# Peeling the first two batches out of the VectorE and TensorE loops of the layernorm and QKV projection stage

A Trainium2 kernel in raw Bass, reviewed for correctness before it was run.

## The reference

~~~python
import numpy as np
import jax
import jax.numpy as jnp
def _softmax(x, axis=-1):
    return jax.nn.softmax(x, axis=axis)
def _gelu(x):
    return jax.nn.gelu(x, approximate=True)
def _silu(x):
    return jax.nn.silu(x)
def _sigmoid(x):
    return jax.nn.sigmoid(x)
def _layernorm(x, axis=-1, eps=1e-05):
    m = jnp.mean(x, axis=axis, keepdims=True)
    v = jnp.var(x, axis=axis, keepdims=True)
    return (x - m) / jnp.sqrt(v + eps)
def _scatter_add(tgt, idx, src, axis=0):
    return tgt.at[idx].add(src)
def _segment_sum(src, seg, n):
    return jax.ops.segment_sum(src, seg, n)
kernel_name = 'mk_seq_preln_d1_jaxref_r8_72a439'
def setup_inputs(seed: int=0):
    np.random.seed(seed)
    _w = jnp.asarray
    def _L0_attn_setup():
        import jax, jax.numpy as jnp
        import numpy as np
        B, N, D = (4, 512, 128)
        H, F = (16, 128)
        HD = D // H
        key = jax.random.key(seed)
        k1, k2, k3, k4, k5 = jax.random.split(key, 5)
        x = jax.random.normal(k1, (B, N, D), dtype=jnp.float32)
        W_qkv = jax.random.normal(k2, (3 * D, D), dtype=jnp.float32) * np.sqrt(2.0 / D)
        proj = jax.random.normal(k3, (H, HD, F), dtype=jnp.float32) / np.sqrt(HD)
        W_out = jax.random.normal(k4, (D, D), dtype=jnp.float32) * np.sqrt(2.0 / D)
        b_out = jnp.zeros((D,), dtype=jnp.float32)
        return {'x': x, 'W_qkv': W_qkv, 'proj': proj, 'W_out': W_out, 'b_out': b_out}
    _L0_attn_in = _L0_attn_setup()
    def _L0_ffn_setup():
        import jax, jax.numpy as jnp
        import numpy as np
        EMBED_DIM = 128
        HIDDEN_DIM = 512
        NUM_EXPERTS = 8
        TOP_K = 2
        key = jax.random.key(seed)
        ks = jax.random.split(key, 4)
        std1 = float(np.sqrt(2.0 / EMBED_DIM))
        std2 = float(np.sqrt(2.0 / HIDDEN_DIM))
        x = jax.random.normal(ks[0], (1, 256, EMBED_DIM), dtype=jnp.float32)
        w_router = jax.random.normal(ks[1], (EMBED_DIM, NUM_EXPERTS), dtype=jnp.float32) * 0.02
        w1 = jax.random.normal(ks[2], (NUM_EXPERTS, EMBED_DIM, HIDDEN_DIM), dtype=jnp.float32) * std1
        b1 = jnp.zeros((NUM_EXPERTS, HIDDEN_DIM), dtype=jnp.float32)
        w2 = jax.random.normal(ks[3], (NUM_EXPERTS, HIDDEN_DIM, EMBED_DIM), dtype=jnp.float32) * std2
        b2 = jnp.zeros((NUM_EXPERTS, EMBED_DIM), dtype=jnp.float32)
        return {'x': x, 'w_router': w_router, 'w1': w1, 'b1': b1, 'w2': w2, 'b2': b2}
    _L0_ffn_in = _L0_ffn_setup()
    _d = {'L0_attn_x': _L0_attn_in['x'], 'L0_attn_W_qkv': _L0_attn_in['W_qkv'], 'L0_attn_proj': _L0_attn_in['proj'], 'L0_attn_W_out': _L0_attn_in['W_out'], 'L0_attn_b_out': _L0_attn_in['b_out'], 'L0_ffn_w_router': _L0_ffn_in['w_router'], 'L0_ffn_w1': _L0_ffn_in['w1'], 'L0_ffn_b1': _L0_ffn_in['b1'], 'L0_ffn_w2': _L0_ffn_in['w2'], 'L0_ffn_b2': _L0_ffn_in['b2']}
    _x0 = _d['L0_attn_x']
    _d['L0_attn_x'] = jax.random.normal(jax.random.fold_in(jax.random.key(seed), 1), (8, 256, 128), dtype=_x0.dtype)
    del _x0
    return _d
def reference(L0_attn_x, L0_attn_W_qkv, L0_attn_proj, L0_attn_W_out, L0_attn_b_out, L0_ffn_w_router, L0_ffn_w1, L0_ffn_b1, L0_ffn_w2, L0_ffn_b2):
    def _L0_attn_ref(x, W_qkv, proj, W_out, b_out):
        import jax, jax.numpy as jnp
        import numpy as np
        B, N, D = (4, 512, 128)
        H, F = (16, 128)
        HD = D // H
        b, n, d = x.shape
        qkv = x @ W_qkv.T
        q, k, v = jnp.split(qkv, 3, axis=-1)
        reshp = lambda t: t.reshape(b, n, H, HD).transpose(0, 2, 1, 3)
        q, k, v = (reshp(q), reshp(k), reshp(v))
        q_p = jax.nn.elu(jnp.einsum('bhnd,hdf->bhnf', q, proj)) + 1.0
        k_p = jax.nn.elu(jnp.einsum('bhnd,hdf->bhnf', k, proj)) + 1.0
        kv = jnp.einsum('bhnf,bhnd->bhfd', k_p, v)
        attn = jnp.einsum('bhnf,bhfd->bhnd', q_p, kv)
        k_sum = k_p.sum(axis=2)
        z = 1.0 / (jnp.einsum('bhnf,bhf->bhn', q_p, k_sum) + 1e-08)
        attn = attn * z[..., None]
        attn = attn.transpose(0, 2, 1, 3).reshape(b, n, d)
        return attn @ W_out.T + b_out
    def _L0_ffn_ref(x, w_router, w1, b1, w2, b2):
        import jax, jax.numpy as jnp
        import numpy as np
        EMBED_DIM = 128
        HIDDEN_DIM = 512
        NUM_EXPERTS = 8
        TOP_K = 2
        orig_shape = x.shape
        xf = x.reshape(-1, EMBED_DIM)
        logits = xf @ w_router
        probs = jax.nn.softmax(logits, axis=-1)
        topk_w, topk_idx = jax.lax.top_k(probs, TOP_K)
        mask = jax.nn.one_hot(topk_idx, NUM_EXPERTS, dtype=xf.dtype)
        weights = jnp.sum(topk_w[..., None] * mask, axis=1)
        h = jnp.einsum('te,ieh->tih', xf, w1) + b1
        h = jax.nn.gelu(h)
        out = jnp.einsum('tih,ihe->tie', h, w2) + b2
        out = jnp.sum(out * weights[..., None], axis=1)
        return out.reshape(orig_shape)
    x = L0_attn_x
    x = x + _L0_attn_ref(_layernorm(x, axis=-1), L0_attn_W_qkv, L0_attn_proj, L0_attn_W_out, L0_attn_b_out)
    x = x + _L0_ffn_ref(_layernorm(x, axis=-1), L0_ffn_w_router, L0_ffn_w1, L0_ffn_b1, L0_ffn_w2, L0_ffn_b2)
    return x
_drawn_inputs = setup_inputs
def setup_inputs(seed=0):
    import zlib
    import numpy as np
    out = dict(_drawn_inputs(seed))
    spreads = {'L0_attn_b_out': (0.0, 0.1), 'L0_ffn_b1': (0.0, 0.377), 'L0_ffn_b2': (0.0, 0.378)}
    factors = {}
    for name, (base, spread) in spreads.items():
        noise = np.random.default_rng([zlib.crc32(name.encode()), seed]).standard_normal(out[name].shape)
        drawn = base * np.exp(spread * noise) if base else spread * noise
        out[name] = jnp.asarray(drawn.astype(out[name].dtype))
    for name, factor in factors.items():
        out[name] = (out[name] * factor).astype(out[name].dtype)
    return out
~~~

## The kernel before

This version passed the check below.

~~~python
from contextlib import ExitStack
import concourse.bass as bass
from concourse import mybir
F32 = mybir.dt.float32
F32R = mybir.dt.float32r
U32 = mybir.dt.uint32
ALU = mybir.AluOpType
ACT = mybir.ActivationFunctionType
AX = mybir.AxisListType
P = 128
D = 128
B, N = 8, 256
T = B * N // P
TPB = N // P
H, HD, F = 16, 8, 128
G = 4
HG = H // G
KS = 97
U = 16
RING = 4
FR = 8
VW = HD + 1
E, HID = 8, 512
C = HID // P
GT = 512
NG = T * P // GT
EPS = 1e-5
def build(nc, x, wqkvT, proj3, woT, bout, wr, w1, b1, w2, b2, ident, expert_no, pick, out):
    with ExitStack() as ctx:
        def sb(name, shape, dt=F32):
            return ctx.enter_context(nc.sbuf_tensor(name, shape, dt))
        def ps(name, shape):
            return ctx.enter_context(nc.psum_tensor(name, shape, F32))
        def sem(name):
            return ctx.enter_context(nc.semaphore(name))
        ident_s = sb("ident_s", [P, P])
        wqkvT_s = sb("wqkvT_s", [D, 3 * D])
        woT_s = sb("woT_s", [D, D])
        bout_s = sb("bout_s", [1, D])
        ones_row = sb("ones_row", [1, P])
        proj_raw = sb("proj_raw", [96, H * F])
        proj_st = sb("proj_st", [KS, H * F], F32R)
        wr_s = sb("wr_s", [D, E])
        w1_s = sb("w1_s", [D, E, HID])
        w2_s = sb("w2_s", [P, E, C, D])
        b1_s = sb("b1_s", [P, E, C])
        b2_s = sb("b2_s", [E, D])
        expert_no_s = sb("expert_no_s", [P, E])
        pick_s = sb("pick_s", [E, E, P])
        half_neg = sb("half_neg", [P, 2])
        x_all = sb("x_all", [P, T, D])
        xn = sb("xn", [P, 2, TPB, D])
        stats = sb("stats", [P, 2, TPB, 6])
        mv = sb("mv", [P, 2, TPB, 2])
        rstd = sb("rstd", [P, 2, TPB])
        xnT = sb("xnT", [D, 2, N])
        qk_hi = sb("qk_hi", [D, 2, T * P], F32R)
        qk_lo = sb("qk_lo", [D, 2, T * P], F32R)
        v_ext = sb("v_ext", [P, T, H, VW])
        stack = sb("stack", [KS, 2, G, 2, N], F32R)
        exps = sb("exps", [P, RING, 512])
        feats = sb("feats", [P, FR, 512])
        kv = sb("kv", [F, 2, H * VW])
        rden = sb("rden", [P, TPB * H])
        attn = sb("attn", [P, TPB, D])
        attnT = sb("attnT", [D, N])
        x1 = sb("x1", [P, T, D])
        xn2 = sb("xn2", [P, TPB, D])
        xn2T = sb("xn2T", [D, T * P])
        lmax = sb("lmax", [P, T])
        lexp = sb("lexp", [P, T, E])
        lsum = sb("lsum", [P, T])
        probs = sb("probs", [P, T, E])
        top8 = sb("top8", [P, T, 8])
        topi = sb("topi", [P, T, 8], U32)
        topf = sb("topf", [P, T, 2])
        chosen = sb("chosen", [P, 2, T, E])
        gate = sb("gate", [P, T, E])
        gateT = sb("gateT", [E, T * P])
        gel = sb("gel", [P, 4, GT])
        gs = sb("gs", [P, 4, GT])
        yT = sb("yT", [D, GT])
        res = sb("res", [P, GT // P, D])
        feat_ps = ps("feat_ps", [P, RING, 512])
        ta_ps = ps("ta_ps", [P, 2, 256])
        qk_ps = ps("qk_ps", [P, 512])
        kv_ps = ps("kv_ps", [P, 512])
        at_ps = ps("at_ps", [P, 512])
        kv_p = kv_ps[:, 0:H * VW]
        y_p = qk_ps[:, 0:TPB * D]
        consts_in = sem("consts_in")
        projw_in = sem("projw_in")
        ffw_in = sem("ffw_in")
        x_in = sem("x_in")
        set_up = sem("set_up")
        proj_split = sem("proj_split")
        ln_stats = sem("ln_stats")
        ln_mv = sem("ln_mv")
        ln_veps = sem("ln_veps")
        ln_rstd = sem("ln_rstd")
        ln_xn = sem("ln_xn")
        xnT_ps = sem("xnT_ps")
        xnT_sb = sem("xnT_sb")
        qk_mm = sem("qk_mm")
        v_mm = sem("v_mm")
        hi_done = sem("hi_done")
        lo_done = sem("lo_done")
        v_done = sem("v_done")
        stack_in = [sem("stack_in_even"), sem("stack_in_odd")]
        feat_mm = sem("feat_mm")
        exp_done = sem("exp_done")
        feat_done = sem("feat_done")
        feat_used = sem("feat_used")
        kv_sb = sem("kv_sb")
        den_done = sem("den_done")
        rden_done = sem("rden_done")
        attn_done = sem("attn_done")
        attnT_ps = sem("attnT_ps")
        attnT_sb = sem("attnT_sb")
        y_mm = sem("y_mm")
        x1_done = sem("x1_done")
        l2_stats = sem("l2_stats")
        l2_mv = sem("l2_mv")
        l2_veps = sem("l2_veps")
        l2_rstd = sem("l2_rstd")
        l2_xn = sem("l2_xn")
        xn2T_ps = sem("xn2T_ps")
        xn2T_sb = sem("xn2T_sb")
        logit_mm = sem("logit_mm")
        route = sem("route")
        lexp_done = sem("lexp_done")
        gateT_ps = sem("gateT_ps")
        gateT_sb = sem("gateT_sb")
        hid_mm = sem("hid_mm")
        gelu_done = sem("gelu_done")
        wb_mm = sem("wb_mm")
        gs_done = sem("gs_done")
        ex_mm = sem("ex_mm")
        yT_sb = sem("yT_sb")
        back_ps = sem("back_ps")
        res_done = sem("res_done")
        stored = sem("stored")
        dve_met, pool_met, sp_met = sem("dve_met"), sem("pool_met"), sem("sp_met")
        lg_all = qk_ps[:, 0:T * E].rearrange("p (t e) -> p t e", e=E)
        block = ctx.enter_context(nc.Block())
        @block.sync
        def _(sp):
            xt = x.rearrange("(t p) d -> p t d", p=P)
            sp.dma_start(x_all[:, 0:4, :], xt[:, 0:4, :]).then_inc(x_in, 16)
            sp.dma_start(ident_s[:], ident).then_inc(consts_in, 16)
            sp.dma_start(wqkvT_s[:], wqkvT).then_inc(consts_in, 16)
            sp.dma_start(woT_s[:], woT).then_inc(consts_in, 16)
            sp.dma_start(bout_s[:], bout).then_inc(consts_in, 16)
            sp.dma_start(proj_raw[:], proj3).then_inc(projw_in, 16)
            sp.dma_start(x_all[:, 4:T, :], xt[:, 4:T, :]).then_inc(x_in, 16)
            sp.dma_start(wr_s[:], wr).then_inc(consts_in, 16)
            sp.dma_start(expert_no_s[:], expert_no).then_inc(consts_in, 16)
            sp.dma_start(pick_s[:], pick).then_inc(consts_in, 16)
            sp.dma_start(w1_s[:], w1.rearrange("e d h -> d e h")).then_inc(ffw_in, 16)
            sp.dma_start(w2_s[:], w2.rearrange("e (c p) d -> p e c d", p=P)).then_inc(ffw_in, 16)
            sp.dma_start(b1_s[:], b1).then_inc(ffw_in, 16)
            sp.dma_start(b2_s[:], b2).then_inc(ffw_in, 16)
            hi_v = qk_hi[:].bitcast(F32).rearrange("p s (b n) -> p s b n", n=N)
            lo_v = qk_lo[:].bitcast(F32).rearrange("p s (b n) -> p s b n", n=N)
            st = stack[:].bitcast(F32)
            def stack_batch(b, k):
                for g in range(G):
                    rows = slice(32 * g, 32 * g + 32)
                    for at, src in ((0, hi_v), (32, lo_v), (64, hi_v)):
                        sp.dma_start(st[at:at + 32, k, g, :, :], src[rows, :, b, :]).then_inc(stack_in[k], 16)
            for b in range(2):
                sp.wait_ge(hi_done, b + 1)
                sp.wait_ge(lo_done, b + 1)
                stack_batch(b, b)
            with sp.Fori(1, B // 2) as i:
                for k in range(2):
                    sp.wait_ge(feat_mm, i * (2 * U) + (k - 1) * U)
                    sp.sem_inc(sp_met)
                    sp.wait_ge(hi_done, i * 2 + (k + 1))
                    sp.sem_inc(sp_met)
                    sp.wait_ge(lo_done, i * 2 + (k + 1))
                    sp.sem_inc(sp_met)
                    hv = qk_hi[:].bitcast(F32).rearrange("p s (i k n) -> p s i k n", n=N, k=2)
                    lv = qk_lo[:].bitcast(F32).rearrange("p s (i k n) -> p s i k n", n=N, k=2)
                    for g in range(G):
                        rows = slice(32 * g, 32 * g + 32)
                        for at, src in ((0, hv), (32, lv), (64, hv)):
                            sp.dma_start(st[at:at + 32, k, g, :, :], src[rows, :, i, k, :]).then_inc(stack_in[k], 16)
            ot = out.rearrange("(g t p) d -> g p t d", p=P, t=GT // P)
            for g in range(NG):
                sp.wait_ge(res_done, g + 1)
                sp.dma_start(ot[g], res[:]).then_inc(stored, 16)
                sp.wait_ge(stored, 16 * (g + 1))
        @block.gpsimd
        def _(pool):
            pool.memset(ones_row[:], 1.0).then_inc(set_up, 1)
            pool.memset(half_neg[:], -0.5).then_inc(set_up, 1)
            pool.memset(v_ext[:, :, :, HD:VW], 1.0).then_inc(set_up, 1)
            pool.wait_ge(set_up, 5)
            def rstd_of(b, k, m_sem, v_sem, r_sem):
                pool.wait_ge(m_sem, b * 2 + 2)
                pool.sem_inc(pool_met)
                pool.tensor_scalar(rstd[:, k, :], mv[:, k, :, 1], EPS, None, ALU.add).then_inc(v_sem, 1)
                pool.wait_ge(v_sem, b + 1)
                pool.tensor_tensor(rstd[:, k, :], rstd[:, k, :], half_neg[:], ALU.pow).then_inc(r_sem, 1)
            with pool.Fori(0, B // 2) as i:
                for k in range(2):
                    rstd_of(i * 2 + k, k, ln_mv, ln_veps, ln_rstd)
            with pool.Fori(0, B // 2) as i:
                for k in range(2):
                    rstd_of(i * 2 + k, k, l2_mv, l2_veps, l2_rstd)
        def batches(eng, body):
            body(0, 0, 0, True, False)
            with eng.Fori(0, B // 2 - 1) as i:
                body(i * 2 + 1, 1, i, True, True)
                body(i * 2 + 2, 0, i + 1, True, True)
            body(B - 1, 1, B // 2 - 1, True, True)
            body(B, 0, B // 2, False, True)
        x_v = x_all[:].rearrange("p (i k) d -> p i (k d)", k=2)
        x1_v = x1[:].rearrange("p (i k) d -> p i (k d)", k=2)
        xn2T_v = xn2T[:].rearrange("p (b n) -> p b n", n=N)
        def at(view, b):
            return view[:, b, :]
        @block.vector
        def _(dve):
            dve.memset(stack[96:97, :, :, :, :].bitcast(F32), 1.0).then_inc(set_up, 1)
            dve.memset(proj_st[96:97, :].bitcast(F32), 1.0).then_inc(set_up, 1)
            dve.wait_ge(projw_in, 16)
            dve.tensor_copy(proj_st[0:96, :], proj_raw[:]).then_inc(proj_split, 1)
            dve.wait_ge(proj_split, 1)
            dve.tensor_tensor(proj_st[64:96, :], proj_raw[64:96, :], proj_st[64:96, :].bitcast(F32),
                              ALU.subtract).then_inc(proj_split, 1)
            xs = x_all[:].rearrange("p (i k j) d -> p i k j d", k=2, j=TPB)
            hi_s = qk_hi[:].rearrange("p s (i k n) -> p s i k n", k=2, n=N)
            lo_s = qk_lo[:].rearrange("p s (i k n) -> p s i k n", k=2, n=N)
            def lo_part(b, i, k):
                dve.wait_ge(hi_done, b + 1)
                dve.tensor_tensor(lo_s[:, :, i, k, :], qk_ps[:].rearrange("p (s n) -> p s n", s=2),
                                  hi_s[:, :, i, k, :].bitcast(F32), ALU.subtract).then_inc(lo_done, 1)
            dve.wait_ge(x_in, 32)
            with dve.Fori(0, B // 2) as i:
                for k in range(2):
                    b = i * 2 + k
                    for j in range(TPB):
                        dve.bn_stats(stats[:, k, j, :], xs[:, i, k, j, :]).then_inc(ln_stats, 1)
                    for j in range(TPB):
                        dve.wait_ge(ln_stats, b * 2 + (j + 1))
                        dve.sem_inc(dve_met)
                        dve.bn_aggr(mv[:, k, j, :], stats[:, k, j, :]).then_inc(ln_mv, 1)
                    dve.wait_ge(ln_rstd, b + 1)
                    dve.wait_ge(xnT_ps, b)
                    for j in range(TPB):
                        dve.tensor_scalar(xn[:, k, j, :], xs[:, i, k, j, :], mv[:, k, j, 0:1], rstd[:, k, j:j + 1],
                                          ALU.subtract, ALU.mult).then_inc(ln_xn, 1)
                    lo_part(b, i, k)
            def body(b, k, r, units, tail):
                for u in range(U if units else 0):
                    dve.wait_ge(exp_done, b * U + (u + 1))
                    if not (isinstance(b, int) and b * U + u < FR):
                        dve.wait_ge(feat_used, b * U + (u + 1 - FR))
                    dve.scalar_tensor_tensor(out=feats[:, u % FR, :], in0=exps[:, u % RING, :], scalar=1.0,
                                             in1=feat_ps[:, u % RING, :], op0=ALU.min, op1=ALU.max
                                             ).then_inc(feat_done, 1)
                    if tail:
                        piece(b, k, u)
                if not units:
                    for u in range(U):
                        piece(b, k, u)
            def piece(b, k, u):
                kp = 1 - k
                ap = at_ps[:, 0:TPB * H * VW].rearrange("p (t v) -> p t v", v=VW)
                if u == 5:
                    dve.wait_ge(feat_used, b * U)
                    dve.tensor_scalar(rden[:], ap[:, :, HD], 1e-8, None, ALU.add).then_inc(den_done, 1)
                    dve.wait_ge(den_done, b)
                    dve.reciprocal(rden[:], rden[:]).then_inc(rden_done, 1)
                    dve.wait_ge(rden_done, b)
                    dve.tensor_tensor(attn[:].rearrange("p j (h d) -> p (j h) d", d=HD), ap[:, :, 0:HD],
                                      rden[:].rearrange("p (t o) -> p t o", o=1).to_broadcast((P, TPB * H, HD)),
                                      ALU.mult).then_inc(attn_done, 1)
                if u == 9:
                    dve.wait_ge(y_mm, b)
                    dve.tensor_tensor(at(x1_v, b - 1), y_p, at(x_v, b - 1), ALU.add).then_inc(x1_done, 1)
                    dve.wait_ge(x1_done, b)
                    dve.sem_inc(dve_met)
                    xv = at(x1_v, b - 1).rearrange("p (j d) -> p j d", j=TPB)
                    for j in range(TPB):
                        dve.bn_stats(stats[:, k, j, :], xv[:, j, :]).then_inc(l2_stats, 1)
                if u == 10:
                    for j in range(TPB):
                        dve.wait_ge(l2_stats, b * 2 + (j - 1))
                        dve.sem_inc(dve_met)
                        dve.bn_aggr(mv[:, kp, j, :], stats[:, k, j, :]).then_inc(l2_mv, 1)
                if u == 12:
                    dve.wait_ge(l2_rstd, b)
                    xv = at(x1_v, b - 1).rearrange("p (j d) -> p j d", j=TPB)
                    for j in range(TPB):
                        dve.tensor_scalar(xn2[:, j, :], xv[:, j, :], mv[:, kp, j, 0:1], rstd[:, kp, j:j + 1],
                                          ALU.subtract, ALU.mult).then_inc(l2_xn, 1)
            batches(dve, body)
            dve.wait_ge(logit_mm, T)
            step = 0
            def link(ins):
                nonlocal step
                step += 1
                ins.then_inc(route, 1)
                dve.wait_ge(route, step)
            link(dve.tensor_reduce(lmax[:], lg_all, AX.X, ALU.max))
            bc = lambda t: t.rearrange("p (t o) -> p t o", o=1).to_broadcast((P, T, E))
            link(dve.tensor_tensor(lexp[:], lg_all, bc(lmax[:]), ALU.subtract))
            dve.wait_ge(lexp_done, 1)
            link(dve.tensor_reduce(lsum[:], lexp[:], AX.X, ALU.add))
            link(dve.reciprocal(lsum[:], lsum[:]))
            link(dve.tensor_tensor(probs[:], lexp[:], bc(lsum[:]), ALU.mult))
            for t in range(T):
                ins = dve.max(top8[:, t, :], probs[:, t, :])
            link(ins)
            for t in range(T):
                ins = dve.max_index(topi[:, t, :], top8[:, t, :], probs[:, t, :])
            link(ins)
            link(dve.tensor_copy(topf[:], topi[:, :, 0:2]))
            en = expert_no_s[:].rearrange("p (o e) -> p o e", o=1).to_broadcast((P, T, E))
            for r in range(2):
                link(dve.tensor_tensor(chosen[:, r, :, :], en,
                                       topf[:, :, r:r + 1].to_broadcast((P, T, E)), ALU.is_equal))
            link(dve.tensor_tensor(chosen[:, 0, :, :], chosen[:, 0, :, :], chosen[:, 1, :, :], ALU.add))
            link(dve.tensor_tensor(gate[:], probs[:], chosen[:, 0, :, :], ALU.mult))
            dve.wait_ge(ffw_in, 64)
            for g in range(NG):
                n = g * E
                for e in range(E):
                    for c in range(C):
                        m = (n + e) * C + c
                        dve.wait_ge(gelu_done, m + 1)
                        dve.wait_ge(wb_mm, n + e + 1)
                        if m >= 4:
                            dve.wait_ge(ex_mm, m - 3)
                        dve.tensor_tensor(gs[:, c, :], gel[:, c, :], at_ps[:], ALU.mult).then_inc(gs_done, 1)
                dve.wait_ge(back_ps, g + 1)
                if g:
                    dve.wait_ge(stored, 16 * g)
                dve.tensor_tensor(res[:].rearrange("p t d -> p (t d)"), kv_ps[:],
                                  x1[:, 4 * g:4 * g + 4, :].rearrange("p t d -> p (t d)"),
                                  ALU.add).then_inc(res_done, 1)
        @block.scalar
        def _(act):
            hi_s = qk_hi[:].rearrange("p s (i k n) -> p s i k n", k=2, n=N)
            v_s = v_ext[:].rearrange("p (i k j) h v -> p i k (j h) v", k=2, j=TPB)
            with act.Fori(0, B // 2) as i:
                for k in range(2):
                    b = i * 2 + k
                    act.wait_ge(xnT_ps, b + 1)
                    act.copy(xnT[:, k, :], ta_ps[:, 0, :]).then_inc(xnT_sb, 1)
                    act.wait_ge(qk_mm, b + 1)
                    act.copy(hi_s[:, :, i, k, :], qk_ps[:].rearrange("p (s n) -> p s n", s=2)).then_inc(hi_done, 1)
                    act.wait_ge(v_mm, b + 1)
                    act.copy(v_s[:, i, k, :, 0:HD],
                             ta_ps[:, 0, :].rearrange("p (t d) -> p t d", d=HD)).then_inc(v_done, 1)
            def body(b, k, r, units, tail):
                for u in range(U if units else 0):
                    if u == 12:
                        act.wait_ge(feat_used, b * U + 8)
                        act.copy(kv[:, k, :], kv_p).then_inc(kv_sb, 1)
                    act.wait_ge(feat_mm, b * U + (u + 1))
                    act.activation(exps[:, u % RING, :], feat_ps[:, u % RING, :], ACT.Exp,
                                   bias=-1.0).then_inc(exp_done, 1)
                    if tail:
                        piece(b, k, u)
                if not units:
                    for u in range(U):
                        piece(b, k, u)
            def piece(b, k, u):
                if u == 9:
                    act.wait_ge(attnT_ps, b)
                    act.copy(attnT[:], ta_ps[:, 1, :]).then_inc(attnT_sb, 1)
                if u == 15:
                    act.wait_ge(xn2T_ps, b)
                    act.copy(at(xn2T_v, b - 1), ta_ps[:, 1, :]).then_inc(xn2T_sb, 1)
            batches(act, body)
            act.wait_ge(route, 2)
            act.activation(lexp[:], lexp[:], ACT.Exp).then_inc(lexp_done, 1)
            act.wait_ge(ffw_in, 64)
            for g in range(NG):
                act.wait_ge(gateT_ps, g + 1)
                act.copy(gateT[:, g * GT:(g + 1) * GT], ta_ps[0:E, :, :].rearrange("p a n -> p (a n)")
                         ).then_inc(gateT_sb, 1)
            for g in range(NG):
                for e in range(E):
                    for c in range(C):
                        m = (g * E + e) * C + c
                        act.wait_ge(hid_mm, m + 1)
                        if m >= 4:
                            act.wait_ge(gs_done, m - 3)
                        act.activation(gel[:, c, :], feat_ps[:, c, :], ACT.Gelu_apprx_tanh,
                                       bias=b1_s[:, e, c:c + 1]).then_inc(gelu_done, 1)
                act.wait_ge(ex_mm, (g + 1) * E * C)
                act.copy(yT[:], qk_ps[:]).then_inc(yT_sb, 1)
        @block.tensor
        def _(pe):
            pe.wait_ge(consts_in, 16 * 7)
            pe.wait_ge(set_up, 5)
            with pe.Fori(0, B // 2) as i:
                for k in range(2):
                    b = i * 2 + k
                    pe.wait_ge(ln_xn, b * 2 + 2)
                    pe.wait_ge(v_done, b)
                    for j in range(TPB):
                        mm = pe.transpose(ta_ps[:, 0, j * P:(j + 1) * P], xn[:, k, j, :], ident_s[:])
                    mm.then_inc(xnT_ps, 1)
                    pe.wait_ge(xnT_sb, b + 1)
                    pe.wait_ge(lo_done, b)
                    for s in range(2):
                        mm = pe.matmul(qk_ps[:, s * N:(s + 1) * N], wqkvT_s[:, s * D:(s + 1) * D], xnT[:, k, :],
                                       start=True, stop=True)
                    mm.then_inc(qk_mm, 1)
                    for j in range(TPB):
                        mm = pe.matmul(ta_ps[:, 0, j * P:(j + 1) * P], xnT[:, k, j * P:(j + 1) * P],
                                       wqkvT_s[:, 2 * D:3 * D], start=True, stop=True)
                    mm.then_inc(v_mm, 1)
            pe.wait_ge(proj_split, 2)
            v_t = v_ext[:].rearrange("p (b j) h v -> p b (j h v)", j=TPB)
            def feature(b, k, u):
                slot = u % RING
                if u < 8:
                    g, j = u // 2, u % 2
                    mm = pe.matmul(feat_ps[:, slot, :], stack[:, k, g, 1, j * P:(j + 1) * P],
                                   proj_st[:, g * 512:(g + 1) * 512], start=True, stop=True)
                else:
                    for h in (2 * (u - 8), 2 * (u - 8) + 1):
                        mm = pe.matmul(feat_ps[:, slot, (h % 2) * N:(h % 2 + 1) * N],
                                       proj_st[:, h * F:(h + 1) * F], stack[:, k, h // HG, 0, :],
                                       start=True, stop=True)
                mm.then_inc(feat_mm, 1)
            def kv_group(b, k, g):
                for h in range(HG * g, HG * g + HG):
                    for j in range(TPB):
                        f = feats[:, (2 * g + j) % FR, (h % HG) * F:(h % HG + 1) * F]
                        v0 = (j * H + h) * VW
                        mm = pe.matmul(kv_ps[:, h * VW:(h + 1) * VW], f, v_t[:, b, v0:v0 + VW],
                                       start=(j == 0), stop=(j == TPB - 1))
                mm.then_inc(feat_used, 2)
            def attn_unit(k, m):
                for h in (2 * m, 2 * m + 1):
                    for j in range(TPB):
                        f = feats[:, (8 + m) % FR, (h % 2) * N + j * P:(h % 2) * N + (j + 1) * P]
                        o = (j * H + h) * VW
                        mm = pe.matmul(at_ps[:, o:o + VW], f, kv[:, k, h * VW:(h + 1) * VW], start=True, stop=True)
                mm.then_inc(feat_used, 1)
            def body(b, k, r, units, tail):
                if units:
                    pe.wait_ge(stack_in[k], r * (12 * 16) + 12 * 16)
                for u in range(U):
                    if units:
                        if not (isinstance(b, int) and b * U + u < RING):
                            pe.wait_ge(feat_done, b * U + (u + 1 - RING))
                        feature(b, k, u)
                        if u in (5, 7, 9, 11):
                            g = (u - 5) // 2
                            pe.wait_ge(feat_done, b * U + (2 * g + 2))
                            kv_group(b, k, g)
                        if u >= 12:
                            if u == 12:
                                pe.wait_ge(kv_sb, b + 1)
                                if not (isinstance(b, int) and b == 0):
                                    pe.wait_ge(attn_done, b)
                            pe.wait_ge(feat_done, b * U + (u - 3))
                            attn_unit(k, u - 12)
                    if tail and u < 4:
                        pe.wait_ge(feat_done, b * U + (u - 3))
                        attn_unit(1 - k, u + 4)
                    if tail and u == 8:
                        pe.wait_ge(attn_done, b)
                        if not (isinstance(b, int) and b == 1):
                            pe.wait_ge(xn2T_sb, b - 1)
                        for j in range(TPB):
                            mm = pe.transpose(ta_ps[:, 1, j * P:(j + 1) * P], attn[:, j, :], ident_s[:])
                        mm.then_inc(attnT_ps, 1)
                    if tail and u == 11:
                        pe.wait_ge(attnT_sb, b)
                        for j in range(TPB):
                            yo = qk_ps[:, j * D:(j + 1) * D]
                            pe.matmul(yo, attnT[:, j * P:(j + 1) * P], woT_s[:], start=True, stop=False)
                            mm = pe.matmul(yo, ones_row[:], bout_s[:], start=False, stop=True)
                        mm.then_inc(y_mm, 1)
                    if tail and u == 15:
                        pe.wait_ge(l2_xn, b * 2)
                        for j in range(TPB):
                            mm = pe.transpose(ta_ps[:, 1, j * P:(j + 1) * P], xn2[:, j, :], ident_s[:])
                        mm.then_inc(xn2T_ps, 1)
            batches(pe, body)
            pe.wait_ge(xn2T_sb, B)
            for t in range(T):
                mm = pe.matmul(qk_ps[:, t * E:(t + 1) * E], xn2T[:, t * P:(t + 1) * P], wr_s[:], start=True, stop=True)
                mm.then_inc(logit_mm, 1)
            pe.wait_ge(route, 12)
            for g in range(NG):
                if g:
                    pe.wait_ge(gateT_sb, g)
                for t in range(4):
                    mm = pe.transpose(ta_ps[0:E, t // 2, (t % 2) * P:(t % 2 + 1) * P], gate[:, 4 * g + t, :], ident_s[:])
                mm.then_inc(gateT_ps, 1)
            pe.wait_ge(gateT_sb, NG)
            pe.wait_ge(ffw_in, 64)
            def up(m):
                g, e, c = m // (E * C), m // C % E, m % C
                if m >= 4:
                    pe.wait_ge(gelu_done, m - 3)
                pe.matmul(feat_ps[:, c, :], w1_s[:, e, c * P:(c + 1) * P], xn2T[:, g * GT:(g + 1) * GT],
                          start=True, stop=True).then_inc(hid_mm, 1)
            def down(m):
                g, e, c = m // (E * C), m // C % E, m % C
                if m % (E * C) == 0:
                    if g:
                        pe.wait_ge(yT_sb, g)
                    pe.matmul(qk_ps[:], b2_s[:], gateT[:, g * GT:(g + 1) * GT], start=True, stop=False)
                if c == 0:
                    if m:
                        pe.wait_ge(gs_done, m)
                    pe.matmul(at_ps[:], pick_s[:, e, :], gateT[:, g * GT:(g + 1) * GT], start=True,
                              stop=True).then_inc(wb_mm, 1)
                pe.wait_ge(gs_done, m + 1)
                pe.matmul(qk_ps[:], w2_s[:, e, c, :], gs[:, c, :], start=False,
                          stop=(m % (E * C) == E * C - 1)).then_inc(ex_mm, 1)
            M = NG * E * C
            for m in range(M + 4):
                if m < M:
                    up(m)
                if m >= 4:
                    down(m - 4)
                    if (m - 3) % (E * C) == 0:
                        g = (m - 3) // (E * C) - 1
                        pe.wait_ge(yT_sb, g + 1)
                        if g:
                            pe.wait_ge(res_done, g)
                        for t in range(4):
                            mm = pe.transpose(kv_ps[:, t * P:(t + 1) * P], yT[:, t * P:(t + 1) * P], ident_s[:])
                        mm.then_inc(back_ps, 1)
_OUT = (B, N, D)
def kernel(L0_attn_x, L0_attn_W_qkv, L0_attn_proj, L0_attn_W_out, L0_attn_b_out, L0_ffn_w_router,
           L0_ffn_w1, L0_ffn_b1, L0_ffn_w2, L0_ffn_b2):
    import numpy as np
    import concourse.bacc as bacc
    from concourse.bass_utils import run_bass_kernel_spmd
    proj = np.asarray(L0_attn_proj)
    proj3 = np.zeros((3, HG, HD, G, HG, F), proj.dtype)
    for j in range(HG):
        proj3[:, j, :, :, j, :] = proj.reshape(G, HG, HD, F)[:, j].transpose(1, 0, 2)
    pick = np.zeros((E, E, P), np.float32)
    for e in range(E):
        pick[e, e, :] = 1.0
    arrays = {
        "x": np.asarray(L0_attn_x).reshape(T * P, D),
        "wqkvT": np.asarray(L0_attn_W_qkv).T,
        "proj3": proj3.reshape(96, H * F),
        "woT": np.asarray(L0_attn_W_out).T,
        "bout": np.asarray(L0_attn_b_out).reshape(1, D),
        "wr": np.asarray(L0_ffn_w_router),
        "w1": np.asarray(L0_ffn_w1),
        "b1": np.asarray(L0_ffn_b1).reshape(E, C, P).transpose(2, 0, 1),
        "w2": np.asarray(L0_ffn_w2),
        "b2": np.asarray(L0_ffn_b2),
        "ident": np.eye(P, dtype=np.float32),
        "expert_no": np.tile(np.arange(E, dtype=np.float32), (P, 1)),
        "pick": pick,
    }
    arrays = {k: np.ascontiguousarray(v) for k, v in arrays.items()}
    nc = bacc.Bacc("TRN2", target_bir_lowering=False, num_devices=1)
    args = [nc.dram_tensor(k, v.shape, mybir.dt.from_np(v.dtype), kind="ExternalInput").ap() for k, v in arrays.items()]
    out = nc.dram_tensor("out", (T * P, D), F32, kind="ExternalOutput").ap()
    build(nc, *args, out)
    r = run_bass_kernel_spmd(nc, [arrays], core_ids=[0])
    return r.results[0]["out"].reshape(B, N, D)
~~~

## The change

The first-layernorm loop on VectorE and the transpose-and-project loop on TensorE become functions, `norm` and `project`. A helper, `pairs`, emits batches 0 and 1 as straight-line code and batches 2 to 7 in a `Fori(1, B // 2)` loop. With the batch number known at build time, batch 0 can omit its waits for a value of zero, and the first two batches need no register arithmetic. ScalarE and GpSimd keep their four-trip loops, since every engine still handles the same eight batches in the same order.

~~~diff
--- before.py
+++ after.py
@@ -208,8 +208,16 @@
                     rstd_of(i * 2 + k, k, ln_mv, ln_veps, ln_rstd)
             with pool.Fori(0, B // 2) as i:
                 for k in range(2):
                     rstd_of(i * 2 + k, k, l2_mv, l2_veps, l2_rstd)
+        def is_first(b):
+            return isinstance(b, int) and b == 0
+        def pairs(eng, body):
+            body(0, 0, 0)
+            body(1, 0, 1)
+            with eng.Fori(1, B // 2) as i:
+                body(i * 2, i, 0)
+                body(i * 2 + 1, i, 1)
         def batches(eng, body):
             body(0, 0, 0, True, False)
             with eng.Fori(0, B // 2 - 1) as i:
                 body(i * 2 + 1, 1, i, True, True)
@@ -237,23 +245,23 @@
                 dve.wait_ge(hi_done, b + 1)
                 dve.tensor_tensor(lo_s[:, :, i, k, :], qk_ps[:].rearrange("p (s n) -> p s n", s=2),
                                   hi_s[:, :, i, k, :].bitcast(F32), ALU.subtract).then_inc(lo_done, 1)
             dve.wait_ge(x_in, 32)
-            with dve.Fori(0, B // 2) as i:
-                for k in range(2):
-                    b = i * 2 + k
-                    for j in range(TPB):
-                        dve.bn_stats(stats[:, k, j, :], xs[:, i, k, j, :]).then_inc(ln_stats, 1)
-                    for j in range(TPB):
-                        dve.wait_ge(ln_stats, b * 2 + (j + 1))
-                        dve.sem_inc(dve_met)
-                        dve.bn_aggr(mv[:, k, j, :], stats[:, k, j, :]).then_inc(ln_mv, 1)
-                    dve.wait_ge(ln_rstd, b + 1)
+            def norm(b, i, k):
+                for j in range(TPB):
+                    dve.bn_stats(stats[:, k, j, :], xs[:, i, k, j, :]).then_inc(ln_stats, 1)
+                for j in range(TPB):
+                    dve.wait_ge(ln_stats, b * 2 + (j + 1))
+                    dve.sem_inc(dve_met)
+                    dve.bn_aggr(mv[:, k, j, :], stats[:, k, j, :]).then_inc(ln_mv, 1)
+                dve.wait_ge(ln_rstd, b + 1)
+                if not is_first(b):
                     dve.wait_ge(xnT_ps, b)
-                    for j in range(TPB):
-                        dve.tensor_scalar(xn[:, k, j, :], xs[:, i, k, j, :], mv[:, k, j, 0:1], rstd[:, k, j:j + 1],
-                                          ALU.subtract, ALU.mult).then_inc(ln_xn, 1)
-                    lo_part(b, i, k)
+                for j in range(TPB):
+                    dve.tensor_scalar(xn[:, k, j, :], xs[:, i, k, j, :], mv[:, k, j, 0:1], rstd[:, k, j:j + 1],
+                                      ALU.subtract, ALU.mult).then_inc(ln_xn, 1)
+                lo_part(b, i, k)
+            pairs(dve, norm)
             def body(b, k, r, units, tail):
                 for u in range(U if units else 0):
                     dve.wait_ge(exp_done, b * U + (u + 1))
                     if not (isinstance(b, int) and b * U + u < FR):
@@ -398,26 +406,27 @@
         @block.tensor
         def _(pe):
             pe.wait_ge(consts_in, 16 * 7)
             pe.wait_ge(set_up, 5)
-            with pe.Fori(0, B // 2) as i:
-                for k in range(2):
-                    b = i * 2 + k
-                    pe.wait_ge(ln_xn, b * 2 + 2)
+            def project(b, i, k):
+                pe.wait_ge(ln_xn, b * 2 + 2)
+                if not is_first(b):
                     pe.wait_ge(v_done, b)
-                    for j in range(TPB):
-                        mm = pe.transpose(ta_ps[:, 0, j * P:(j + 1) * P], xn[:, k, j, :], ident_s[:])
-                    mm.then_inc(xnT_ps, 1)
-                    pe.wait_ge(xnT_sb, b + 1)
+                for j in range(TPB):
+                    mm = pe.transpose(ta_ps[:, 0, j * P:(j + 1) * P], xn[:, k, j, :], ident_s[:])
+                mm.then_inc(xnT_ps, 1)
+                pe.wait_ge(xnT_sb, b + 1)
+                if not is_first(b):
                     pe.wait_ge(lo_done, b)
-                    for s in range(2):
-                        mm = pe.matmul(qk_ps[:, s * N:(s + 1) * N], wqkvT_s[:, s * D:(s + 1) * D], xnT[:, k, :],
-                                       start=True, stop=True)
-                    mm.then_inc(qk_mm, 1)
-                    for j in range(TPB):
-                        mm = pe.matmul(ta_ps[:, 0, j * P:(j + 1) * P], xnT[:, k, j * P:(j + 1) * P],
-                                       wqkvT_s[:, 2 * D:3 * D], start=True, stop=True)
-                    mm.then_inc(v_mm, 1)
+                for s in range(2):
+                    mm = pe.matmul(qk_ps[:, s * N:(s + 1) * N], wqkvT_s[:, s * D:(s + 1) * D], xnT[:, k, :],
+                                   start=True, stop=True)
+                mm.then_inc(qk_mm, 1)
+                for j in range(TPB):
+                    mm = pe.matmul(ta_ps[:, 0, j * P:(j + 1) * P], xnT[:, k, j * P:(j + 1) * P],
+                                   wqkvT_s[:, 2 * D:3 * D], start=True, stop=True)
+                mm.then_inc(v_mm, 1)
+            pairs(pe, project)
             pe.wait_ge(proj_split, 2)
             v_t = v_ext[:].rearrange("p (b j) h v -> p b (j h v)", j=TPB)
             def feature(b, k, u):
                 slot = u % RING
~~~

## The check

The check is the build for the chip, then a run in the instruction-level simulator with its race detector on. The run must end, and the outputs must be finite and agree with the reference within bounds. The ways it can end:

A. it passes
B. a data race: two accesses to the same memory (SBUF, PSUM or DRAM) that nothing orders, a PSUM bank conflict among them
C. a semaphore race: a wait that different increments can meet, or an increment or clear that is not ordered with a wait and can change what the wait sees
D. deadlock or hang: instructions wait on each other for ever, whether the build finds the cycle, the simulator stops, or the run times out
E. NaN or inf turns up in an output or on the way
F. wrong values: finite, but they differ from the reference by more than the check allows
G. a read of memory that was never written or still holds another tile's data, or an access out of bounds
H. the build refuses the kernel: no space, an operand or instruction that the hardware rules do not allow, or a check of the builder such as low-precision accumulation
I. the chip stops the program with an error

## The review, before the run

The arithmetic is untouched. The risk lies in semaphore counts, the dropped waits, and the seam between static code and loop.

**Batches covered.** `pairs` calls the body with (b, i, k) = (0,0,0) and (1,0,1). Its loop then gives (2i, i, 0) and (2i+1, i, 1) for i = 1..3. That is b = 0..7 once each, with the old i and k.

**Increments per batch.** DVE still gives `ln_stats` 2, `ln_mv` 2, `ln_xn` 2 and `lo_done` 1. PE still gives `xnT_ps`, `qk_mm` and `v_mm` 1 each. The unchanged loops wait for `ln_mv` at 2b+2, and for `xnT_ps`, `qk_mm` and `v_mm` at b+1. End totals are 16 for `ln_xn` and 8 for `lo_done`, as before.

**Dropped waits.** Under `is_first(b)` only `xnT_ps`, `v_done` and `lo_done` at value 0 disappear. Those were true on arrival and ordered nothing. At b=1 the test is false, so the waits for 1 remain. A loop expression is not an `int`, so trips 1 to 3 keep theirs.

**First batch without guards.** `xn[:, 0]`, `ta_ps[:, 0]` and `qk_ps` have no earlier user. Constants are covered by `pe.wait_ge(consts_in, 16 * 7)`, which matches seven DMAs. `x_all` is covered by `dve.wait_ge(x_in, 32)`, which matches two.

**`xn`, two slots.** At b=2 DVE rewrites slot 0 after `xnT_ps` ≥ 2, when both earlier batches have been transposed. Safe across the seam.

**`stats`, `mv`, `rstd`, two slots.** The b=2 `bn_stats` overwrites what the b=0 `bn_aggr` read. Between them DVE waited for `ln_rstd`, which Pool raises only after `ln_mv` reached 2. The `mv` and `rstd` reads by `tensor_scalar` precede `ln_xn`, hence `xnT_ps`, `qk_mm` and `hi_done`. `lo_part` waits for `hi_done` before the next batch. Pool cannot rewrite slot 0 of `rstd` until `ln_mv` reaches 6.

**Same-engine dependencies.** The Trainium skill page "VectorE: DVE Perf Modes" says that program order alone does not protect a DVE read-after-write. `bn_stats` to `bn_aggr` keeps its `ln_stats` wait, and `mv` to `tensor_scalar` is covered through `ln_rstd`.

**`ta_ps` slot 0.** PE transposes, ACT copies out, PE waits `xnT_sb` ≥ b+1, then writes v there. ACT copies v and raises `v_done`, which the next `project` waits for. No overlapping bank access.

**`qk_ps`.** ACT reads it for `hi_done`, then DVE reads it after `wait_ge(hi_done, b + 1)`. PE rewrites it only after `lo_done` ≥ b. DVE and ACT are therefore never in the bank together. The feature and tail stages still come after in program order.

**`xnT`.** ACT overwrites a slot two batches later, after its own `v_mm` wait for the earlier user.

**Deadlock.** For b=0 the chain is DVE statistics, Pool, DVE `ln_xn`, PE transpose, ACT copy, PE QK, ACT hi, DVE lo. Each wait has an earlier producer. At b=1 PE needs `v_done` 1 and `lo_done` 1, both products of batch 0.

**Build.** An integer index in `xs[:, i, k, j, :]` or `hi_s[:, :, i, k, :]` yields the same operand shape as the loop index. `Fori(1, B // 2)` already appears on SP. Both helpers are defined before the vector block. Static and register waits on one semaphore are already mixed in `batches`.

**Numerics and uninitialised reads.** Operations, operands and dtypes are the same, and no read moves ahead of its writer.

**Least trusted place.** `dve.wait_ge(x_in, 32)` now stands directly before `bn_stats`. Elsewhere a wait ahead of `bn_stats` or `bn_aggr` has `dve.sem_inc(dve_met)` in between. Nothing waits for `dve_met`, and SP's static waits precede DMAs without such a step. An immediate wait before a vector instruction is ordinary here. A builder restriction would be the only way this fails.

Chances: A 93%, B 2%, C 1%, D 1%, E 0.5%, F 0.5%, G 0.5%, H 1%, I 0.5%.

Forecast: A.

## The result

The version passed the check.

## Which parts matter

Each of these was run through the same check:

- the change without its part at lines 241 to 255 (from `with dve.Fori(0, B // 2) as i:`) of the kernel before: passed the check
- the change without its part at lines 402 to 419 (from `with pe.Fori(0, B // 2) as i:`) of the kernel before: passed the check

## Why

The change alters how eight batches are emitted on two engines, not what any batch does. The full version passed. So did each version with one engine's loop left as it was, which means peeled and looped forms work beside each other. What follows is traced from the code; no single wait was removed in a run.

**Batch coverage.** `body(0, 0, 0)` and `body(1, 0, 1)` give batches 0 and 1. `eng.Fori(1, B // 2)` then runs i = 1, 2, 3 and gives 2 to 7. VectorE raises `ln_xn` by 2 per batch, 16 in all, and the last TensorE wait is 7 * 2 + 2 = 16. Starting the loop at 0 beside the two peeled calls would have repeated batches 0 and 1. Later waits would then have been met by the wrong increments.

**Which waits went.** `is_first` holds only for a Python integer equal to 0. Only waits for the value 0 are omitted, and those hold on arrival. The loop value is not an `int`, so every loop trip keeps its waits.

**`ta_ps`.** It has 2 * 256 fp32 columns, 2 KiB per partition, the size of one bank. Slot 0 carries the transposes and then v. `pe.wait_ge(xnT_sb, b + 1)` holds the v matmuls until ScalarE has copied the transposes. `pe.wait_ge(v_done, b)` holds the next transposes until v is copied out. Had `is_first` also covered batch 1, TensorE could have started batch 1 on `ln_xn` ≥ 4 alone. VectorE reaches that after `hi_done` 1, but ScalarE copies v only after raising `hi_done`. The transpose could then have met that read in one bank (not run).

**`qk_ps`.** ScalarE reads it for `qk_hi`, and VectorE reads it after `dve.wait_ge(hi_done, b + 1)`. TensorE writes it again after `pe.wait_ge(lo_done, b)`. Three engines use the bank in turn, in peeled and looped batches alike.

**`xn` slots.** Batch 2 writes slot 0 again. `dve.wait_ge(xnT_ps, b)` asks for 2, so batch 0 has been transposed. By hand trace a second chain already covers this: `lo_part` of batch b − 1 waits for `hi_done` ≥ b. That value follows `qk_mm`, `xnT_sb` and `xnT_ps` of the same batch. The wait looks redundant for ordering; a version without it was not run.

**`mv` and `rstd` slots.** Before batch 2 rewrites slot 0 of `mv`, VectorE has waited for `hi_done` 1. That follows TensorE's use of `ln_xn` 2, raised by the batch 0 reads. For batch 2, GpSimd rewrites slot 0 of `rstd` after waiting for `ln_mv` ≥ 6, later still. Within a batch, `dve.wait_ge(ln_stats, b * 2 + (j + 1))` keeps `bn_aggr` behind `bn_stats`.

**The seam.** The last batch still leaves `xnT_ps` and `lo_done` at 8. The code after `pairs(dve, norm)` and `pairs(pe, project)` is unchanged and meets the same totals.

The evidence does not settle which of the remaining waits are necessary. It also does not show whether peeling saves any time, since no timing is printed.

## On a chip

The simulator pass does not show that the peeled form runs correctly or faster on a chip; no chip run is shown. The Trainium skill's page "PSUM — Partial Sum Buffer" says that two engines in one bank and quadrant at once raise an error and can corrupt data, so `ta_ps` and `qk_ps` depend there on the `xnT_sb`, `v_done`, `hi_done` and `lo_done` waits quoted above.

## The review in hindsight

The forecast of A was right. The deciding step was "Under `is_first(b)` only `xnT_ps`, `v_done` and `lo_done` at value 0 disappear", together with "At b=1 the test is false, so the waits for 1 remain." That reduced the change to a question of coverage and totals, which the review also counted: b = 0..7 once each, 16 for `ln_xn`, 8 for `lo_done`.

The place named as least trusted, `dve.wait_ge(x_in, 32)` directly before `bn_stats`, caused no failure: the full version was built and passed.

One small point could be sharper. The review credits the `xnT_ps` wait with protecting the `xn` slots, but `lo_part`'s wait on `hi_done` already implies that order. This does not affect the forecast.

## What to carry to other kernels

When leading trips of a loop are written out, list the iteration numbers that the peeled calls and the remaining loop produce together, and compare each semaphore's total with the final waits on the other engines. For every wait that a guard removes, work out its value in that trip: a `wait_ge` for 0 orders nothing, while a wait for 1 may be the only thing that keeps two engines out of one PSUM bank. Here the engines did not have to be peeled alike: versions with only one of the two loops peeled passed too, and the increments per batch are the same in them.
